# A change to a kernel

A Trainium2 kernel in raw Bass. Each change is traced through the code before it is run; then its result is given, and at the end why.

## The inputs

The reference program's inputs, by name, type and shape:

~~~text
x: float32 [8, 256, 160]
ctx_2048: float32 [8, 512, 256]
fside_S_0: float32 [256]
L0_xattn_Wq: float32 [160, 160]
L0_xattn_Wk: float32 [256, 160]
L0_xattn_Wv: float32 [256, 160]
L0_xattn_Wk_ip: float32 [256, 160]
L0_xattn_Wv_ip: float32 [256, 160]
L0_xattn_Wout: float32 [160, 160]
L0_xattn_bout: float32 [160]
L1_xattn_Wq: float32 [160, 160]
L1_xattn_Wk: float32 [160, 256]
L1_xattn_Wv: float32 [160, 256]
L1_xattn_Wk_ip: float32 [160, 256]
L1_xattn_Wv_ip: float32 [160, 256]
L1_xattn_Wo: float32 [160, 160]
L1_xattn_bo: float32 [160]
~~~

## The kernel

This version passes the check below. Parts that the changes do not touch are left out, as marked.

~~~python
from contextlib import ExitStack
import concourse.bass as bass
from concourse import mybir
F32 = mybir.dt.float32
BF16 = mybir.dt.bfloat16
ACT = mybir.ActivationFunctionType
ALU = mybir.AluOpType
AX = mybir.AxisListType.X
B, S, C, CD, L, T = 8, 256, 160, 256, 512, 77
H = 20
D = C // H
SCALE = float(D) ** -0.5
SEM_SCALE = 0.5
P = 128
LAYERS = 2
ITEMS = LAYERS * B
HG = 4
NG = H // HG
QT = S // P
KC = L // P
PARTS = 3
STACK = PARTS * PARTS * D
MROW = 96
MR = 2 * PARTS
KROWS = MROW + MR
RING = 10
FUSED = 4
VW = 32
IPC = 9
class Signal:
    def __init__(self, sem, per, unit=1):
        self.sem, self.per, self.unit = sem, per, unit
    def start(self, eng):
        eng.sem_inc(self.sem, self.per * self.unit)
    def at(self, turn, count):
        return turn * (self.per * self.unit) + (self.per + count) * self.unit
def build(nc, xT, ctxT, mask, wk_text, wk_ip, wv_text, wv_ip, wq, wo, bo,
          ident, key_kind, value_ones, den_pick, first_rows, out):
    k_stack = nc.dram_tensor("k_stack", (LAYERS, B, PARTS, PARTS, D * H, L), BF16, kind="Internal").ap()
    q_stack = nc.dram_tensor("q_stack", (LAYERS, B, PARTS, PARTS, D * H, S), BF16, kind="Internal").ap()
    sem_q_dram = nc.dram_tensor("sem_q_dram", (B, P, QT, L - T), F32, kind="Internal").ap()
    sem_k_dram = nc.dram_tensor("sem_k_dram", (B, P, PARTS, KC * S), BF16, kind="Internal").ap()
    sem_k32_dram = nc.dram_tensor("sem_k32_dram", (B, P, KC * S), F32, kind="Internal").ap()
    x1_dram = nc.dram_tensor("x1_dram", (B, C, S), F32, kind="Internal").ap()
    CT = C - P
    with ExitStack() as ctx:
        def sb(name, shape, dt=F32):
            return ctx.enter_context(nc.sbuf_tensor(name, shape, dt))
        def sem(name):
            return ctx.enter_context(nc.semaphore(name))
# ... lines 51 to 61 left out
        mask_sb = sb("mask_sb", [P, LAYERS, QT])
        ctx_sb = sb("ctx_sb", [P, 2, L])
        x_sb = sb("x_sb", [P, 2, S])
        kt32 = sb("kt32", [P, 2, T])
        qt32 = sb("qt32", [P, 2, S])
        gram = sb("gram", [T, L])
        e_txt = sb("e_txt", [P, QT, T])
        p_txt = sb("p_txt", [P, QT, T])
        pT_txt = sb("pT_txt", [T, S])
        stat = sb("stat", [P, 4, QT])
        ks = sb("ks", [P, NG, HG, L], BF16)
        qs = sb("qs", [P, NG, HG, S], BF16)
        vals = sb("vals", [P, LAYERS, B, KC + 1, C])
        vtile = sb("vtile", [P, NG, KC, HG, VW])
# ... lines 76 to 82 stand in the diff
        mrow = sb("mrow", [MR * HG, S], BF16)
        pv_sb = sb("pv_sb", [P, S])
        inv = sb("inv", [P, QT, HG, 2])
        inv_wide = sb("inv_wide", [P, QT, HG, VW])
        sem_k32 = sb("sem_k32", [P, KC * S])
        hs = sb("hs", [P, NG, S])
        res = sb("res", [P, 2, S])
        y_sb = sb("y_sb", [P, 2, S])
        q_parts = sb("q_parts", [P, PARTS, 2 * S], BF16)
        q_rest = sb("q_rest", [P, 2 * S])
        UNITS = ["k0", "krem", "q", "k1", "s0", "s1"]
        flat = probs[:, :, :].rearrange("p a b -> p (a b)")
        half = PARTS * L // 2
# ... lines 96 to 101 stand in the diff
        misc = ctx.enter_context(nc.psum_tensor("misc", [P, 512], F32))
        pbank = [sc[0][:, 0, :], sc[0][:, 1, :], sc[1][:, 0, :], sc[1][:, 1, :],
# ... lines 104 to 111 stand in the diff
        waited_dve = sem("waited_dve")
        ctx_in = Signal(sem("ctx_in"), 2, 16)
        x_in = Signal(sem("x_in"), 2, 16)
        products = Signal(sem("products"), 16)
        act_prep = Signal(sem("act_prep"), 20)
        dve_prep = Signal(sem("dve_prep"), 13)
        split_done = Signal(sem("split_done"), 12)
        unit_stored = [Signal(sem(f"stored_{u}"), k, 16) for u, k in zip(UNITS, (3, 6, 6, 3, 1, 1))]
        sem_q_stored = Signal(sem("sem_q_stored"), 1, 16)
        sem_k32_stored = Signal(sem("sem_k32_stored"), 1, 16)
        prep_signals = [ctx_in, x_in, products, act_prep, dve_prep, split_done, sem_q_stored, sem_k32_stored, *unit_stored]
        kq_in = [Signal(sem(f"kq_in{g}"), 2, 16) for g in range(NG)]
        a_ready = Signal(sem("a_ready"), 2 * H)
        a_taken = Signal(sem("a_taken"), 2 * H)
        m_split = Signal(sem("m_split"), 4 * NG)
        m_turned = Signal(sem("m_turned"), NG)
        m_row_out = Signal(sem("m_row_out"), NG)
        m_row_in = Signal(sem("m_row_in"), HG * NG, 16)
        s_ready = Signal(sem("s_ready"), H)
        probs_ready = Signal(sem("probs_ready"), H)
# ... lines 132 to 144 left out
        y_ready = Signal(sem("y_ready"), 2)
# ... lines 146 to 148 left out
        q1_rest = Signal(sem("q1_rest"), 1)
# ... lines 150 to 155 left out
        dma_signals = [ctx_in, x_in, *unit_stored, sem_q_stored, sem_k32_stored, *kq_in, m_row_in, sem_q_in, sem_k_in,
                       res_in, y_stored, q1_stored]
        N_WEIGHTS = 6 + 5 * LAYERS
        pe_job = {n: i + 1 for i, n in enumerate(
            ["k0", "krem", "q", "k1", "gram", "v0", "v1", "v2",
             "txt", "v3", "v4", "pT", "semq0", "semq1", "s0", "s1"])}
        act_job = {n: i + 1 for i, n in enumerate(
            ["k0_32", "k0_hi", "krem_32", "krem_hi", "q_32", "q_hi", "k1_hi", "gram", "v0", "v1", "v2",
             "e0", "e1", "v3", "v4", "pT", "s0_32", "s0_hi", "s1_32", "s1_hi"])}
        dve_job = {n: i + 1 for i, n in enumerate(
            ["k0_r", "krem_r", "q_r", "k1_r", "max", "nmax", "rsum", "p0", "p1", "semq0", "semq1",
             "s0_r", "s1_r"])}
        block = ctx.enter_context(nc.Block())
        def passes(item):
            def run(eng):
                for layer in range(LAYERS):
# ... lines 172 to 175 left out
                    item(n0 + B - 1, layer)
            return run
        def q1_here(n, layer):
            return (layer == 0 and not (isinstance(n, int) and n == 0)) or (isinstance(n, int) and n == B)
        def made(layer, j):
            return (2, 1, 4, 3)[j] if layer == 0 else j + 1
        def y_here(n):
            return not (isinstance(n, int) and n == 0)
        @block.sync
        def _(sp):
# ... lines 186 to 209 left out
            const(mask_sb[:, 0, :], mask)
            def store_batch(b, load_next):
                for u, name in enumerate(UNITS):
                    if name == "s0":
                        if load_next:
# ... lines 215 to 221 stand in the diff
                    if name in ("s0", "s1"):
# ... lines 223 to 229 stand in the diff
                            dst = k_stack[int(name[1]), b, r, :, 0:P, :]
                            sp.dma_start(dst.rearrange("i c k -> c i k"), src).then_inc(done, 16)
                        elif name == "krem":
                            for layer in range(LAYERS):
                                dst = k_stack[layer, b, r, :, P:C, :]
                                sp.dma_start(dst.rearrange("i c k -> c i k"),
                                             src[layer * CT:(layer + 1) * CT]).then_inc(done, 16)
                        else:
                            dst = q_stack[0, b, :, r, 0:P, :]
# ... lines 239 to 255 stand in the diff
                sp.dma_start(qs[0:STACK, g, :, :], q_stack[layer, b].rearrange(
                    "j i (d h) k -> (j i d) h k", d=D)[:, HG * g:HG * g + HG, :]).then_inc(kq_in[g].sem, 16)
            def load_sem_q(n, b):
                sp.dma_start(sem_q[:, :, :], sem_q_dram[b]).then_inc(sem_q_in.sem, 16)
            def m_rows(n, g):
# ... lines 261 to 270 stand in the diff
                edge = isinstance(n, int)
                last_of_layer = edge and b == B - 1
                nxt = None if edge and n == ITEMS - 1 else ((1, 0) if last_of_layer else (layer, b + 1))
                for g in range(NG):
                    if g == 0 and layer == 0:
# ... lines 276 to 278 left out
                        sp.dma_start(sem_k32[:, :], sem_k32_dram[b]).then_inc(sem_k_in.sem, 16)
                    if g >= 1 and nxt is not None:
                        sp.wait_ge(s_ready.sem, s_ready.at(n, HG * g))
                        if g == 1 and nxt[0] == 1:
                            sp.wait_ge(q1_stored.sem, q1_stored.at(nxt[1], 6))
                        load_kq(*nxt, g - 1)
# ... lines 285 to 293 stand in the diff
                        src = xT if layer == 0 else x1_dram
                        sp.dma_start(res[:, 0, :], src[b, 0:P, :]).then_inc(res_in.sem, 16)
                        sp.dma_start(res[0:CT, 1, :], src[b, P:C, :]).then_inc(res_in.sem, 16)
# ... lines 297 to 313 stand in the diff
                sp.dma_start(dst[0:P, :], y_sb[:, 0, :]).then_inc(y_stored.sem, 16)
                sp.dma_start(dst[P:C, :], y_sb[0:CT, 1, :]).then_inc(y_stored.sem, 16)
            passes(item)(sp)
            store_y(ITEMS - 1, 1)
            sp.wait_ge(y_stored.sem, y_stored.at(ITEMS - 1, 2))
        @block.gpsimd
# ... lines 320 to 330 stand in the diff
                    pool.wait_ge(unit_stored[u].sem, unit_stored[u].at(b, 0))
                    pool.sem_inc(waited_pool, 1)
# ... lines 333 to 336 left out
            def place_values(n, layer, b, g):
# ... lines 338 to 342 left out
                pool.tensor_copy(vtile[:, g, 0:1, :, 0:D], v(0, 1))
                pool.tensor_copy(vtile[:, g, :, :, IPC:IPC + D], v(1, KC + 1)).then_inc(v_placed.sem, 1)
# ... lines 345 to 362 left out
            def widen(n, layer, g):
# ... lines 364 to 366 left out
                shape = (P, QT, HG, IPC)
                pool.tensor_copy(inv_wide[:, :, :, 0:IPC], inv[:, :, :, 0:1].broadcast_to(shape))
                pool.tensor_tensor(inv_wide[:, :, :, IPC:2 * IPC], inv[:, :, :, 1:2].broadcast_to(shape),
                                   mask_sb[:, layer, :].rearrange("p (t a b) -> p t a b", a=1, b=1)
                                   .broadcast_to(shape), ALU.mult).then_inc(inv_widened.sem, 1)
            pool.wait_ge(weights_in, N_WEIGHTS * 16)
            for s in (act_prep,):
                pool.wait_ge(s.sem, s.at(B - 1, act_job["s1_hi"]))
            pool.wait_ge(kinds_in, 2 * H * 16)
            for g in range(NG - 1):
                place_values(0, 0, 0, g)
            split_max(0, 0)
            def item(n, layer):
                b = n - layer * B
                edge = isinstance(n, int)
                last_of_layer = edge and b == B - 1
                nxt = None if edge and n == ITEMS - 1 else ((1, 0) if last_of_layer else (layer, b + 1))
                for g in range(NG):
                    if g < NG - 1:
                        split_max(n, g + 1)
                    elif nxt is not None:
                        split_max(n + 1, 0)
                    if g == 0:
                        if not (edge and n == 0):
                            pool.wait_ge(pv_ready.sem, pv_ready.at(n, 0))
                        place_values(n, layer, b, NG - 1)
                    if g >= 2 and nxt is not None:
                        pool.wait_ge(pv_ready.sem, pv_ready.at(n, g - 1))
                        place_values(n + 1, *nxt, g - 2)
                    if g == NG - 1 and nxt is not None:
                        pool.wait_ge(pv_ready.sem, pv_ready.at(n, NG - 1))
                        place_values(n + 1, *nxt, NG - 2)
                    if g > 0:
# ... lines 400 to 406 stand in the diff
                        pool.tensor_copy(q_parts[:, 1, :], q_rest[:, :]).then_inc(q1_split.sem, 1)
                        pool.wait_ge(q1_split.sem, q1_split.at(n - 1, 1))
# ... lines 409 to 411 left out
            widen(ITEMS - 1, 1, NG - 1)
        @block.tensor
        def _(pe):
# ... lines 415 to 417 left out
            def free_bank(b, name):
                last = {"k0": ("a", "e1", 0), "krem": ("a", "v3", 0), "q": ("a", "v4", 0), "k1": ("a", "pT", 0),
                        "gram": ("d", "semq0", 0), "v0": ("d", "semq1", 0), "v1": ("d", "s0_r", 0),
                        "v2": ("d", "s1_r", 0), "txt": ("d", "k0_r", 1), "v3": ("d", "krem_r", 1),
                        "v4": ("d", "q_r", 1), "pT": ("d", "k1_r", 1), "semq0": ("a", "gram", 1),
                        "semq1": ("a", "v0", 1), "s0": ("a", "v1", 1), "s1": ("a", "v2", 1)}[name]
                sig, jobs = (act_prep, act_job) if last[0] == "a" else (dve_prep, dve_job)
                pe.wait_ge(sig.sem, sig.at(b, jobs[last[1]] - (0 if last[2] else sig.per)))
            def done(mm):
                mm.then_inc(products.sem, 1)
            pe.wait_ge(gram_zeroed, 1)
            with pe.Fori(0, B) as b:
                def keys(name, cols):
                    o = pbank[(pe_job[name] - 1) % 8]
                    free_bank(b, name)
                    for w, ks_ in ((wkt, slice(0, T)), (wki, slice(T, L))):
# ... lines 434 to 460 left out
                free_bank(b, "gram")
                for a in range(2):
                    mm = pe.matmul(pbank[4][0:T, T:L], ctx_sb[:, a, 0:T], ctx_sb[:, a, T:L],
# ... lines 464 to 468 left out
                pe.wait_ge(act_prep.sem, act_prep.at(b, act_job["q_32"]))
                for t in range(QT):
                    pe.matmul(pbank[0][:, t * T:(t + 1) * T], qt32[:, 0, t * P:(t + 1) * P], kt32[:, 0, :],
                              start=True, stop=False)
                    mm = pe.matmul(pbank[0][:, t * T:(t + 1) * T], qt32[0:CT, 1, t * P:(t + 1) * P],
# ... lines 474 to 477 left out
                free_bank(b, "pT")
                pe.wait_ge(dve_prep.sem, dve_prep.at(b, dve_job["p1"]))
                for t in range(QT):
                    mm = pe.transpose(pbank[3][0:T, t * P:(t + 1) * P], p_txt[:, t, :], id_f[:, :])
                done(mm)
                pe.wait_ge(act_prep.sem, act_prep.at(b, act_job["pT"]))
                for t in range(QT):
                    free_bank(b, f"semq{t}")
                    done(pe.matmul(pbank[4 + t][:, 0:L - T], pT_txt[:, t * P:(t + 1) * P], gram[:, T:L],
                                   start=True, stop=True))
                for h in range(2):
                    free_bank(b, f"s{h}")
                    for c in range(2):
                        k = 2 * h + c
# ... lines 492 to 499 stand in the diff
                    pe.wait_ge(kq_in[g].sem, kq_in[g].at(n, 2))
                j, t = divmod(i, QT)
                pe.wait_ge(a_taken.sem, a_taken.at(n, 2 * HG * g + i - 1))
                pe.matmul(bank[t][:, :], qs[0:MROW, g, j, t * P:(t + 1) * P], ks[0:MROW, g, j, :],
                          start=True, stop=True).then_inc(a_ready.sem, 1)
            def by_key(n, layer, g, j):
                h = HG * g + j
                o = sc[j % 2]
                here = layer == 0 and j % 2 == 0
                if made(layer, j) == 1:
                    pe.wait_ge(m_row_in.sem, m_row_in.at(n, HG * (g + 1)))
                if g == 0 and here and j == 0:
                    pe.wait_ge(sem_k_in.sem, sem_k_in.at(n, 2))
                if layer == 0 and j % 2:
                    pe.wait_ge(s_added.sem, s_added.at(n, 2 * g + j // 2))
                else:
                    pe.wait_ge(probs_ready.sem, probs_ready.at(n, h - 1))
                for half_ in range(2):
                    for c in range(2):
                        k = 2 * half_ + c
                        mm = pe.matmul(o[:, half_, c * S:(c + 1) * S], ks[0:KROWS, g, j, k * P:(k + 1) * P],
                                       qs[0:KROWS, g, j, :], start=(not here or c == 0), stop=not here,
                                       skip_group_check=here)
                    if here:
                        for i in range(PARTS):
                            mm = pe.matmul(o[:, half_, :], id_b[:, :], sem_k[:, i, half_ * L:(half_ + 1) * L],
                                           start=False, stop=(i == PARTS - 1), skip_group_check=True)
                mm.then_inc(s_ready.sem, 1)
            def times_values(n, g, chunks):
# ... lines 529 to 532 left out
                for c in chunks:
                    for j in range(HG):
                        mm = pe.matmul(pv_bank[VW * j:VW * (j + 1), 0:S], vtile[:, g, c, j, :],
                                       probs[:, (HG * g + j) % RING, c * S:(c + 1) * S],
                                       start=(c == 0), stop=(c == KC - 1))
                if KC - 1 in chunks:
                    mm.then_inc(pv_ready.sem, 1)
            def denominators(n, g):
                pe.wait_ge(pv_copied.sem, pv_copied.at(n, g + 1))
                for t in range(QT):
                    mm = pe.matmul(pv_bank[:, S + t * 2 * HG:S + (t + 1) * 2 * HG], pv_sb[:, t * P:(t + 1) * P],
                                   pick_sb[:, :], start=True, stop=True)
                mm.then_inc(den_ready.sem, 1)
            def turn_inverses(n, g):
                pe.wait_ge(inv_widened.sem, inv_widened.at(n, g + 1))
                for t in range(QT):
                    mm = pe.transpose(pv_bank[:, S + t * P:S + (t + 1) * P],
                                      inv_wide[:, t, :, :].rearrange("p h r -> p (h r)"), id_f[:, :])
                mm.then_inc(scale_ready.sem, 1)
            def turn_max(n, g):
                pe.wait_ge(m_split.sem, m_split.at(n, 4 * (g + 1)))
                pe.wait_ge(m_row_out.sem, m_row_out.at(n, g))
                for t in range(QT):
                    mm = pe.transpose(misc[0:MR * HG, :].bitcast(BF16)[:, t * P:(t + 1) * P],
                                      mpart[:, t, :, :, :].rearrange("p a b c -> p (a b c)"), id_b[:, :])
                mm.then_inc(m_turned.sem, 1)
# ... lines 559 to 565 stand in the diff
                    mm = pe.matmul(misc[0:c1 - c0, m * S:(m + 1) * S], wo_sb[:, layer, g, c0:c1],
                                   hs[:, g, :], start=(g == 0), stop=(g == NG - 1))
                if 2 * NG - 1 in steps:
# ... lines 569 to 575 stand in the diff
                    mm = pe.matmul(o, wq_sb[0:CT, 1, 1, m * P:(m + 1) * P], y_sb[0:CT, 1, :],
                                   start=False, stop=True)
                mm.then_inc(q1_mm.sem, 1)
# ... lines 579 to 584 stand in the diff
                final = edge and n == ITEMS - 1
                heads = (1, 0, 3, 2) if layer == 0 else (0, 1, 2, 3)
                for g in range(NG):
                    ahead = (n, g + 2) if g + 2 < NG else (None if final else (n + 1, g + 2 - NG))
                    before = (n, g - 1) if g > 0 else (None if edge and n == 0 else (n - 1, NG - 1))
                    def a(i):
                        if ahead is not None:
                            by_query(*ahead, i)
# ... lines 593 to 641 stand in the diff
            denominators(n, NG - 1)
            turn_inverses(n, NG - 1)
            pe.wait_ge(hs_ready.sem, hs_ready.at(n, NG))
            for m, (c0, c1) in enumerate(((0, P), (P, C))):
                for g in range(NG):
                    mm = pe.matmul(misc[0:c1 - c0, m * S:(m + 1) * S], wo_sb[:, 1, g, c0:c1],
# ... lines 648 to 650 left out
        def _(act):
# ... lines 652 to 655 left out
            with act.Fori(0, B) as b:
                def bank_of(name):
                    return pbank[(pe_job[name] - 1) % 8]
                def copy(name, dst, src, **kw):
                    return act.activation(dst, src, kw.pop("func", ACT.Copy), **kw).then_inc(act_prep.sem, 1)
                def high_part(u):
                    act.wait_ge(unit_stored[u].sem, unit_stored[u].at(b, 0))
                    copy("hi", parts[u][:, 0, :], bank_of(UNITS[u]))
                def values(i):
                    act.wait_ge(products.sem, products.at(b, pe_job[f"v{i}"]))
                    keep = {"scale": rows_sb[:, i:i + 1]} if i < 2 else {}
                    copy("v", vals[:, :, bass.ds(b, 1), i, :].rearrange("p l a c -> p (l a) c"),
                         bank_of(f"v{i}")[:, 0:LAYERS * C].rearrange("p (l c) -> p l c", l=LAYERS), **keep)
                act.wait_ge(products.sem, products.at(b, pe_job["k0"]))
                copy("k32", kt32[:, 0, :], bank_of("k0")[:, 0:T])
                high_part(0)
                act.wait_ge(products.sem, products.at(b, pe_job["krem"]))
                copy("k32", kt32[0:CT, 1, :], bank_of("krem")[0:CT, 0:T])
                high_part(1)
                act.wait_ge(products.sem, products.at(b, pe_job["q"]))
                copy("q32", qt32[:, :, :].rearrange("p a s -> p (a s)"), bank_of("q"))
# ... lines 677 to 679 left out
                act.wait_ge(products.sem, products.at(b, pe_job["gram"]))
                copy("gram", gram[:, T:L], bank_of("gram")[0:T, T:L], scale=SEM_SCALE)
                for i in range(3):
                    values(i)
                act.wait_ge(dve_prep.sem, dve_prep.at(b, dve_job["nmax"]))
                for t in range(QT):
                    copy("e", e_txt[:, t, :], bank_of("txt")[:, t * T:(t + 1) * T], func=ACT.Exp,
# ... lines 687 to 689 left out
                act.wait_ge(products.sem, products.at(b, pe_job["pT"]))
                copy("pT", pT_txt[:, :], bank_of("pT")[0:T, 0:S])
# ... lines 692 to 700 stand in the diff
                h = HG * g + j
                if layer == 0 and j % 2:
# ... lines 703 to 709 left out
            def take_m_rows(n, g):
                act.wait_ge(m_turned.sem, m_turned.at(n, g + 1))
                act.wait_ge(m_row_in.sem, m_row_in.at(n, HG * g))
                act.activation(mrow[:, :], misc[0:MR * HG, :].bitcast(BF16)[:, 0:S], ACT.Copy)\
                    .then_inc(m_row_out.sem, 1)
            def copy_pv(n, g):
                act.wait_ge(pv_ready.sem, pv_ready.at(n, g + 1))
                act.wait_ge(hs_ready.sem, hs_ready.at(n, g))
                act.activation(pv_sb[:, :], pv_bank[:, 0:S], ACT.Copy).then_inc(pv_copied.sem, 1)
            take_m_rows(0, 0)
            def item(n, layer):
# ... lines 721 to 738 stand in the diff
            passes(item)(act)
            copy_pv(ITEMS - 1, NG - 1)
        @block.vector
# ... lines 742 to 747 stand in the diff
                    return pbank[(pe_job[name] - 1) % 8]
                def take_rest(u):
                    name = UNITS[u]
                    dve.wait_ge(act_prep.sem, act_prep.at(b, act_job[name + "_hi"]))
                    dve.wait_ge(split_done.sem, split_done.at(b, 2 * u + 2 - split_done.per))
                    dve.tensor_tensor(rest[u], bank_of(name), parts[u][:, 0, :], ALU.subtract)\
                        .then_inc(dve_prep.sem, 1)
# ... lines 755 to 757 left out
                dve.tensor_reduce(stat[:, 0, :], bank_of("txt")[:, 0:QT * T].rearrange("p (t k) -> p t k", t=QT),
                                  AX, ALU.max).then_inc(dve_prep.sem, 1)
                dve.wait_ge(dve_prep.sem, dve_prep.at(b, dve_job["max"]))
                dve.tensor_scalar(stat[:, 1, :], stat[:, 0, :], -SCALE, None, ALU.mult).then_inc(dve_prep.sem, 1)
                dve.wait_ge(act_prep.sem, act_prep.at(b, act_job["e1"]))
                dve.reciprocal(stat[:, 3, :], stat[:, 2, :]).then_inc(dve_prep.sem, 1)
                dve.wait_ge(dve_prep.sem, dve_prep.at(b, dve_job["rsum"]))
                for t in range(QT):
                    dve.tensor_scalar(p_txt[:, t, :], e_txt[:, t, :], stat[:, 3, t:t + 1], None, ALU.mult)\
                        .then_inc(dve_prep.sem, 1)
# ... lines 768 to 774 stand in the diff
                j, t = divmod(i, QT)
                if layer == 0 and g == 0 and i == 0:
# ... lines 777 to 779 left out
                dve.tensor_reduce(mx[:, g, t, 0, j:j + 1], bank[t][:, 0:T], AX, ALU.max)
# ... lines 781 to 787 stand in the diff
                    dve.tensor_reduce(mx[:, g, t, 1, j:j + 1], bank[t][:, T:L], AX, ALU.max)\
                        .then_inc(a_taken.sem, 1)
            def invert(n, g):
                dve.wait_ge(den_ready.sem, den_ready.at(n, g + 1))
                dve.wait_ge(inv_widened.sem, inv_widened.at(n, g))
                dve.reciprocal(inv[:, :, :, :].rearrange("p t h k -> p (t h k)"),
                               pv_bank[:, S:S + QT * 2 * HG]).then_inc(inv_ready.sem, 1)
            def normalise(n, g):
                dve.wait_ge(scale_ready.sem, scale_ready.at(n, g + 1))
                dve.tensor_tensor(hs[:, g, :], pv_sb[:, :], pv_bank[:, S:2 * S], ALU.mult)\
# ... lines 798 to 803 stand in the diff
                dve.wait_ge(pv_ready.sem, pv_ready.at(n, (h - RING) // HG + 1))
                dve.tensor_tensor(probs[:, h % RING, :], sc[1][:, :, :].rearrange("p a b -> p (a b)"),
                                  sem_k32[:, :], ALU.add).then_inc(s_added.sem, 1)
            def finish(n, layer):
                dve.wait_ge(y_mm.sem, y_mm.at(n, 1))
                dve.wait_ge(res_in.sem, res_in.at(n, 2))
                dve.wait_ge(y_stored.sem, y_stored.at(n, 0))
                for m, rows in enumerate((P, CT)):
# ... lines 812 to 817 stand in the diff
            def item(n, layer):
                edge = isinstance(n, int)
                final = edge and n == ITEMS - 1
                next_layer = 1 if edge and n == B - 1 else layer
                for g in range(NG):
                    ahead = (n, layer, g + 2) if g + 2 < NG else (None if final else (n + 1, next_layer, g + 2 - NG))
                    before = (n, g - 1) if g > 0 else (None if edge and n == 0 else (n - 1, NG - 1))
                    def a(*which):
                        for i in which:
                            if ahead is not None:
                                maxima(*ahead, i)
                    a(0)
                    if layer == 0:
                        add_semantic(n, g, 1)
# ... lines 832 to 846 stand in the diff
                            .then_inc(q1_rest.sem, 1)
            passes(item)(dve)
            invert(ITEMS - 1, NG - 1)
            normalise(ITEMS - 1, NG - 1)
            finish(ITEMS - 1, 1)
def kernel(x, ctx_2048, fside_S_0, L0_xattn_Wq, L0_xattn_Wk, L0_xattn_Wv, L0_xattn_Wk_ip, L0_xattn_Wv_ip,
           L0_xattn_Wout, L0_xattn_bout, L1_xattn_Wq, L1_xattn_Wk, L1_xattn_Wv, L1_xattn_Wk_ip,
           L1_xattn_Wv_ip, L1_xattn_Wo, L1_xattn_bo):
    import numpy as np
    import concourse.bacc as bacc
    from concourse.bass_utils import run_bass_kernel_spmd
    f = np.float32
    def dims_first(w):
        return np.asarray(w).reshape(w.shape[0], H, D).transpose(0, 2, 1).reshape(w.shape[0], C)
    def side_by_side(w0, w1):
        w0, w1 = dims_first(w0), dims_first(w1)
        pad = np.zeros((CD, 3 * P - 2 * C), f)
        return np.concatenate([w0[:, :P], w1[:, :P], w0[:, P:], w1[:, P:], pad], axis=1)
    def by_value_rows(w):
        rows = np.zeros((NG, HG, VW, C), f)
        w = np.asarray(w).reshape(NG, HG, D, C)
# ... lines 868 to 870 left out
    wq = np.zeros((LAYERS, C, 2 * P), f)
    wq[0, :, :C] = dims_first(L0_xattn_Wq)
    wq[1, :, :C] = dims_first(np.asarray(L1_xattn_Wq).T)
    kind = np.zeros((MR, L), f)
    kind[:PARTS, :T] = -1
    kind[PARTS:, T:] = -1
    ones = np.zeros((P, KC, VW), f)
    ones[:T, 0, D] = 1
    ones[T:, 0, IPC + D] = 1
    ones[:, 1:, IPC + D] = 1
    den_pick = np.zeros((P, HG, 2), f)
# ... lines 882 to 884 left out
    first_rows = np.zeros((P, 2), f)
    first_rows[:T, 0] = 1
    first_rows[T:, 1] = 1
    arrays = {
        "xT": np.asarray(x).transpose(0, 2, 1),
        "ctxT": np.asarray(ctx_2048).transpose(0, 2, 1),
        "mask": np.asarray(fside_S_0).reshape(QT, P).T,
        "wk_text": side_by_side(L0_xattn_Wk, np.asarray(L1_xattn_Wk).T),
        "wk_ip": side_by_side(L0_xattn_Wk_ip, np.asarray(L1_xattn_Wk_ip).T),
        "wv_text": np.concatenate([np.asarray(L0_xattn_Wv), np.asarray(L1_xattn_Wv).T], axis=1),
        "wv_ip": np.concatenate([np.asarray(L0_xattn_Wv_ip), np.asarray(L1_xattn_Wv_ip).T], axis=1),
        "wq": wq,
# ... lines 897 to 904 stand in the diff
    arrays = {k: np.ascontiguousarray(v) for k, v in arrays.items()}
    nc = bacc.Bacc("TRN2", target_bir_lowering=False, num_devices=1)
    args = [nc.dram_tensor(k, v.shape, mybir.dt.from_np(v.dtype), kind="ExternalInput").ap()
            for k, v in arrays.items()]
    out = nc.dram_tensor("out", (B, C, S), F32, kind="ExternalOutput").ap()
    build(nc, *args, out)
    r = run_bass_kernel_spmd(nc, [arrays], core_ids=[0])
    return np.ascontiguousarray(r.results[0]["out"].transpose(0, 2, 1))
~~~

## The check

Each version is built for the chip and then run in the instruction-level simulator with its race detector on. The run must end, and the outputs must be finite and agree with the reference within bounds. A version can fail by a data race, a semaphore race, a deadlock, NaN or inf, wrong values, a read of memory that it has not written, or a refusal by the build. The simulator fills memory that was never written with NaN and refuses most reads of bytes that still belong to an earlier tile.

## Change 1, to the kernel above

~~~diff
--- before.py
+++ after.py
@@ -76,7 +76,7 @@
         probs = sb("probs", [P, RING, KC * S])
         sem_q = sb("sem_q", [P, QT, L - T])
         sem_k = sb("sem_k", [P, PARTS, KC * S], BF16)
-        fused = sb("fused", [P, FUSED, L - T], BF16)
+        fused = sb("fused", [P, FUSED * (L - T)], BF16)
         mx = sb("mx", [P, NG, QT, 2, HG])
         mres = sb("mres", [P, QT, 2, HG])
         mpart = sb("mpart", [P, QT, 2, PARTS, HG], BF16)
@@ -96,6 +96,8 @@
         parts = [flat[:, u * half:(u + 1) * half].bitcast(BF16).rearrange("p (a b) -> p a b", a=PARTS)
                  for u in range(6)]
         rest = [flat[:, 6 * half + u * L:6 * half + (u + 1) * L] for u in range(6)]
+        sem_k32_out = flat[:, 6 * (half + L):6 * (half + L) + KC * S]
+        sem_q_out = fused[:, :].bitcast(F32).rearrange("p (t k) -> p t k", t=QT)
         bank = [ctx.enter_context(nc.psum_tensor(f"bank{i}", [P, 512], F32)) for i in range(2)]
         sc = [ctx.enter_context(nc.psum_tensor(f"by_key{i}", [P, 2, 512], F32)) for i in range(2)]
         pv_bank = ctx.enter_context(nc.psum_tensor("pv_bank", [P, 512], F32))
@@ -104,8 +106,9 @@
                  bank[0][:, :], bank[1][:, :], pv_bank[:, :], misc[:, :]]
         keys_in = sem("keys_in")
         weights_in = sem("weights_in")
-        init_done = sem("init_done")
+        zeroed = sem("zeroed")
         gram_zeroed = sem("gram_zeroed")
+        pool_init = sem("pool_init")
         kinds_in = sem("kinds_in")
         id_b_ready = sem("id_b_ready")
         waited_pool = sem("waited_pool")
@@ -215,7 +218,7 @@
                             sp.wait_ge(products.sem, products.at(b, pe_job["v4"]))
                             load_batch(b + 1)
                         sp.wait_ge(dve_prep.sem, dve_prep.at(b, dve_job["semq1"]))
-                        sp.dma_start(sem_q_dram[b], sem_q[:, :, :]).then_inc(sem_q_stored.sem, 16)
+                        sp.dma_start(sem_q_dram[b], sem_q_out).then_inc(sem_q_stored.sem, 16)
                     sp.wait_ge(split_done.sem, split_done.at(b, 2 * u + 2))
                     done = unit_stored[u].sem
                     src = parts[u]
@@ -223,7 +226,7 @@
                         h = int(name[1])
                         sp.dma_start(sem_k_dram[b, :, :, h * L:(h + 1) * L], src).then_inc(done, 16)
                         if name == "s1":
-                            sp.dma_start(sem_k32_dram[b], sem_k32[:, :]).then_inc(sem_k32_stored.sem, 16)
+                            sp.dma_start(sem_k32_dram[b], sem_k32_out).then_inc(sem_k32_stored.sem, 16)
                         continue
                     for r in range(PARTS):
                         if name in ("k0", "k1"):
@@ -239,17 +242,6 @@
                             sp.dma_start(dst.rearrange("j c k -> c j k"), src[:, :, 0:S]).then_inc(done, 16)
                             dst = q_stack[0, b, :, r, P:C, :]
                             sp.dma_start(dst.rearrange("j c k -> c j k"), src[0:CT, :, S:2 * S]).then_inc(done, 16)
-            with sp.Fori(0, B - 1) as b:
-                store_batch(b, True)
-            store_batch(B - 1, False)
-            sp.wait_ge(init_done, 4)
-            for g in range(NG):
-                for j in range(HG):
-                    sp.dma_start(ks[MROW:KROWS, g, j, :], key_kind).then_inc(kinds_in, 16)
-                    sp.dma_start(vtile[:, g, :, j, :], value_ones).then_inc(kinds_in, 16)
-            for s in (*unit_stored, sem_q_stored, sem_k32_stored):
-                sp.wait_ge(s.sem, s.at(B - 1, s.per))
-            sp.wait_ge(kinds_in, 2 * H * 16)
             def load_kq(layer, b, g):
                 sp.dma_start(ks[0:STACK, g, :, :], k_stack[layer, b].rearrange(
                     "j i (d h) k -> (j i d) h k", d=D)[:, HG * g:HG * g + HG, :]).then_inc(kq_in[g].sem, 16)
@@ -261,10 +253,22 @@
                 sp.wait_ge(m_row_out.sem, m_row_out.at(n, g + 1))
                 for j in range(HG):
                     sp.dma_start(qs[MROW:KROWS, g, j, :], mrow[j:MR * HG:HG, :]).then_inc(m_row_in.sem, 16)
+            sp.wait_ge(zeroed, 2)
+            sp.dma_start(ks[MROW:KROWS, :, :, :].rearrange("r g j k -> r (g j k)"), key_kind).then_inc(kinds_in, 16)
             for g in range(NG):
-                if g == 0:
-                    load_sem_q(0, 0)
+                sp.dma_start(vtile[:, g, :, :, :], value_ones).then_inc(kinds_in, 16)
+            store_batch(0, True)
+            for s in (*unit_stored, sem_q_stored, sem_k32_stored):
+                sp.wait_ge(s.sem, s.at(0, s.per))
+            for g in range(NG - 1):
                 load_kq(0, 0, g)
+            load_sem_q(0, 0)
+            with sp.Fori(1, B - 1) as b:
+                store_batch(b, True)
+            store_batch(B - 1, False)
+            for s in (*unit_stored, sem_q_stored, sem_k32_stored):
+                sp.wait_ge(s.sem, s.at(B - 1, s.per))
+            load_kq(0, 0, NG - 1)
             m_rows(0, 0)
             def item(n, layer):
                 b = n - layer * B
@@ -285,9 +289,13 @@
                     elif g == 0 and not (edge and n == 0):
                         sp.wait_ge(s_ready.sem, s_ready.at(n, 0))
                         load_kq(layer, b, NG - 1)
-                    if g == 1 and y_here(n):
+                    if g == 2 and y_here(n):
                         store_y(n - 1, 0 if edge and n == B else layer)
-                    if g == 2:
+                    if g < NG - 1:
+                        m_rows(n, g + 1)
+                    elif nxt is not None:
+                        m_rows(n + 1, 0)
+                    if g == 3:
                         sp.wait_ge(y_ready.sem, y_ready.at(n, 0))
                         if layer == 1:
                             sp.wait_ge(y_stored.sem, y_stored.at(b, 2))
@@ -297,17 +305,13 @@
                     if g == 3 and layer == 0 and not last_of_layer:
                         sp.wait_ge(a_taken.sem, a_taken.at(n, 2 * H))
                         load_sem_q(n + 1, b + 1)
-                    if g == 3 and q1_here(n, layer):
+                    if g == 4 and q1_here(n, layer):
                         sp.wait_ge(q1_split.sem, q1_split.at(n - 1, 2))
                         for r in range(PARTS):
                             sp.dma_start(q_stack[1, n - 1, :, r, 0:P, :].rearrange("j c k -> c j k"),
                                          q_parts[:, :, 0:S]).then_inc(q1_stored.sem, 16)
                             sp.dma_start(q_stack[1, n - 1, :, r, P:C, :].rearrange("j c k -> c j k"),
                                          q_parts[0:CT, :, S:2 * S]).then_inc(q1_stored.sem, 16)
-                    if g < NG - 1:
-                        m_rows(n, g + 1)
-                    elif nxt is not None:
-                        m_rows(n + 1, 0)
             def store_y(n, layer):
                 sp.wait_ge(y_ready.sem, y_ready.at(n, 2))
                 dst = (x1_dram if layer == 0 else out)[n - layer * B]
@@ -320,11 +324,8 @@
         def _(pool):
             for s in pool_signals:
                 s.start(pool)
-            pool.memset(mask_sb[:, 1, :], 1.0).then_inc(init_done, 1)
-            pool.memset(gram[:, 0:T], 0.0).then_inc(gram_zeroed, 1)
-            pool.memset(ks[:, :, :, :], 0.0).then_inc(init_done, 1)
-            pool.memset(qs[:, :, :, :], 0.0).then_inc(init_done, 1)
-            pool.memset(inv_wide[:, :, :, :], 0.0).then_inc(init_done, 1)
+            pool.memset(mask_sb[:, 1, :], 1.0).then_inc(pool_init, 1)
+            pool.memset(inv_wide[:, :, :, :], 0.0).then_inc(pool_init, 1)
             with pool.Fori(0, B) as b:
                 for u, name in enumerate(UNITS):
                     pool.wait_ge(dve_prep.sem, dve_prep.at(b, dve_job[name + "_r"]))
@@ -400,7 +401,7 @@
                         widen(n, layer, g - 1)
                     elif not (edge and n == 0):
                         widen(n - 1, 0 if edge and n == B else layer, NG - 1)
-                    if g == 1 and q1_here(n, layer):
+                    if g == 3 and q1_here(n, layer):
                         pool.wait_ge(q1_rest.sem, q1_rest.at(n - 1, 1))
                         pool.wait_ge(q1_stored.sem, q1_stored.at(n - 1, 0))
                         pool.sem_inc(waited_pool, 1)
@@ -492,8 +493,8 @@
                         mm = pe.matmul(pbank[6 + h][:, c * S:(c + 1) * S], gram[:, k * P:(k + 1) * P],
                                        pT_txt[:, :], start=True, stop=True)
                     done(mm)
-            pe.wait_ge(dve_prep.sem, dve_prep.at(B - 1, dve_prep.per))
-            pe.wait_ge(act_prep.sem, act_prep.at(B - 1, act_prep.per))
+            pe.wait_ge(dve_prep.sem, dve_prep.at(B - 1, dve_job["semq1"]))
+            pe.wait_ge(act_prep.sem, act_prep.at(B - 1, act_job["pT"]))
             pe.wait_ge(id_b_ready, 1)
             def by_query(n, g, i):
                 if i == 0:
@@ -559,7 +560,7 @@
             def project_out(n, layer, steps):
                 if 0 in steps:
                     pe.wait_ge(hs_ready.sem, hs_ready.at(n, NG))
-                    pe.wait_ge(m_row_out.sem, m_row_out.at(n + 1, 2))
+                    pe.wait_ge(m_row_out.sem, m_row_out.at(n + 1, 3))
                 for step in steps:
                     m, g = divmod(step, NG)
                     c0, c1 = ((0, P), (P, C))[m]
@@ -569,7 +570,7 @@
                     mm.then_inc(y_mm.sem, 1)
             def project_q1(n):
                 pe.wait_ge(y_ready.sem, y_ready.at(n, 2))
-                pe.wait_ge(m_row_out.sem, m_row_out.at(n + 1, 3))
+                pe.wait_ge(m_row_out.sem, m_row_out.at(n + 1, 4))
                 for m in range(2):
                     o = misc[:, m * S:(m + 1) * S]
                     pe.matmul(o, wq_sb[:, 1, 0, m * P:(m + 1) * P], y_sb[:, 0, :], start=True, stop=False)
@@ -579,6 +580,7 @@
             for g in range(2):
                 for i in range(QT * HG):
                     by_query(0, g, i)
+            pe.wait_ge(dve_prep.sem, dve_prep.at(B - 1, dve_prep.per))
             turn_max(0, 0)
             def item(n, layer):
                 edge = isinstance(n, int)
@@ -593,49 +595,52 @@
                     def values(*chunks):
                         if before:
                             times_values(*before, chunks)
-                    if g == 0:
-                        a(0)
+                    def turn():
+                        if g == 2 and y_here(n):
+                            pe.wait_ge(y_ready.sem, y_ready.at(n - 1, 2))
+                        if g == 3 and q1_here(n, layer):
+                            pe.wait_ge(q1_rest.sem, q1_rest.at(n - 1, 1))
+                        if g < NG - 1:
+                            turn_max(n, g + 1)
+                        elif not final:
+                            turn_max(n + 1, 0)
+                    def out_steps(*steps):
+                        if g == 1 and y_here(n):
+                            project_out(n - 1, 0 if edge and n == B else layer, steps)
+                    by_key(n, layer, g, heads[0])
+                    a(0)
+                    if g == 0 and layer == 0:
+                        turn()
                         values(0, 1)
                         a(1)
                         values(2, 3)
-                        by_key(n, layer, g, heads[0])
+                        by_key(n, layer, g, heads[1])
                         a(2)
-                        by_key(n, layer, g, heads[1])
                     else:
-                        by_key(n, layer, g, heads[0])
-                        a(0)
                         by_key(n, layer, g, heads[1])
                         a(1)
+                        turn()
                         values(0, 1)
                         a(2)
+                        out_steps(0, 1)
                         values(2, 3)
                     a(3)
-                    if g < NG - 1:
-                        if g == 1 and y_here(n):
-                            pe.wait_ge(y_ready.sem, y_ready.at(n - 1, 2))
-                        if g == 2 and q1_here(n, layer):
-                            pe.wait_ge(q1_rest.sem, q1_rest.at(n - 1, 1))
-                        turn_max(n, g + 1)
-                    elif not final:
-                        turn_max(n + 1, 0)
+                    out_steps(2, 3)
                     by_key(n, layer, g, heads[2])
                     a(4)
+                    out_steps(4, 5)
                     if before:
                         denominators(*before)
+                    if g == 2 and q1_here(n, layer):
+                        project_q1(n - 1)
                     by_key(n, layer, g, heads[3])
                     a(5)
+                    out_steps(6, 7)
+                    a(6)
+                    out_steps(8, 9)
+                    a(7)
                     if before:
                         turn_inverses(*before)
-                    a(6)
-                    if g == 0 and y_here(n):
-                        out_layer = 0 if edge and n == B else layer
-                        project_out(n - 1, out_layer, range(0, NG))
-                        a(7)
-                        project_out(n - 1, out_layer, range(NG, 2 * NG))
-                    else:
-                        a(7)
-                    if g == 1 and q1_here(n, layer):
-                        project_q1(n - 1)
             passes(item)(pe)
             n = ITEMS - 1
             times_values(n, NG - 1, range(KC))
@@ -692,9 +697,9 @@
                 for h in range(2):
                     act.wait_ge(products.sem, products.at(b, pe_job[f"s{h}"]))
                     act.wait_ge(sem_k32_stored.sem, sem_k32_stored.at(b, 0))
-                    copy("s32", sem_k32[:, h * L:(h + 1) * L], bank_of(f"s{h}"))
+                    copy("s32", sem_k32_out[:, h * L:(h + 1) * L], bank_of(f"s{h}"))
                     high_part(4 + h)
-            for s in unit_stored:
+            for s in (*unit_stored, sem_k32_stored):
                 act.wait_ge(s.sem, s.at(B - 1, s.per))
             act.wait_ge(split_done.sem, split_done.at(B - 1, split_done.per))
             def exponentials(n, layer, g, j):
@@ -721,18 +726,18 @@
                 edge = isinstance(n, int)
                 for g in range(NG):
                     exponentials(n, layer, g, 0)
+                    if g < NG - 1:
+                        take_m_rows(n, g + 1)
+                    elif not (edge and n == ITEMS - 1):
+                        take_m_rows(n + 1, 0)
                     exponentials(n, layer, g, 1)
                     if g > 0:
                         copy_pv(n, g - 1)
                     elif not (edge and n == 0):
                         copy_pv(n - 1, NG - 1)
-                    if g < NG - 1:
-                        take_m_rows(n, g + 1)
-                    elif not (edge and n == ITEMS - 1):
-                        take_m_rows(n + 1, 0)
                     exponentials(n, layer, g, 2)
                     exponentials(n, layer, g, 3)
-                    if g == 1 and q1_here(n, layer):
+                    if g == 2 and q1_here(n, layer):
                         act.wait_ge(q1_mm.sem, q1_mm.at(n - 1, 1))
                         act.wait_ge(q1_stored.sem, q1_stored.at(n - 1, 0))
                         act.activation(q_parts[:, 0, :], misc[:, :], ACT.Copy).then_inc(q1_hi.sem, 1)
@@ -742,6 +747,9 @@
         def _(dve):
             for s in dve_signals:
                 s.start(dve)
+            dve.memset(gram[:, 0:T], 0.0).then_inc(gram_zeroed, 1)
+            for t in (ks, qs):
+                dve.memset(t[:, :, :, :].rearrange("p g j k -> p (g j k)").bitcast(F32), 0.0).then_inc(zeroed, 1)
             dve.wait_ge(weights_in, N_WEIGHTS * 16)
             with dve.Fori(0, B) as b:
                 def bank_of(name):
@@ -768,7 +776,7 @@
                 dve.wait_ge(sem_q_stored.sem, sem_q_stored.at(b, 0))
                 for t in range(QT):
                     dve.wait_ge(products.sem, products.at(b, pe_job[f"semq{t}"]))
-                    dve.tensor_copy(sem_q[:, t, :], bank_of(f"semq{t}")[:, 0:L - T]).then_inc(dve_prep.sem, 1)
+                    dve.tensor_copy(sem_q_out[:, t, :], bank_of(f"semq{t}")[:, 0:L - T]).then_inc(dve_prep.sem, 1)
                 for u in range(4, 6):
                     take_rest(u)
             def maxima(n, layer, g, i):
@@ -781,7 +789,7 @@
                 if layer == 0:
                     dve.wait_ge(a_taken.sem, a_taken.at(n, i + 1 - FUSED))
                     dve.sem_inc(waited_dve, 1)
-                    dve.tensor_tensor_reduce(fused[:, i % FUSED, :], bank[t][:, T:L], sem_q[:, t, :], 1.0,
+                    dve.tensor_tensor_reduce(fused[:, i % FUSED * (L - T):(i % FUSED + 1) * (L - T)], bank[t][:, T:L], sem_q[:, t, :], 1.0,
                                              -3.0e38, ALU.add, ALU.max, mx[:, g, t, 1, j:j + 1])\
                         .then_inc(a_taken.sem, 1)
                 else:
@@ -798,6 +806,9 @@
                     .then_inc(hs_ready.sem, 1)
             def add_semantic(n, g, j):
                 h = HG * g + j
+                if g == 0 and j == 1 and isinstance(n, int) and n == 0:
+                    for s in (*unit_stored, sem_k32_stored):
+                        dve.wait_ge(s.sem, s.at(B - 1, s.per))
                 if g == 0 and j == 1:
                     dve.wait_ge(sem_k_in.sem, sem_k_in.at(n, 2))
                 dve.wait_ge(s_ready.sem, s_ready.at(n, HG * g + made(0, j)))
@@ -812,6 +823,7 @@
                     dve.scalar_tensor_tensor(out=y_sb[0:rows, m, :], in0=misc[0:rows, m * S:(m + 1) * S],
                                              scalar=bo_sb[0:rows, layer, m:m + 1], in1=res[0:rows, m, :],
                                              op0=ALU.add, op1=ALU.add).then_inc(y_ready.sem, 1)
+            dve.wait_ge(sem_q_stored.sem, sem_q_stored.at(B - 1, 1))
             for g in range(2):
                 for i in range(QT * HG):
                     maxima(0, 0, g, i)
@@ -832,15 +844,15 @@
                     a(1, 2, 3, 4)
                     if layer == 0:
                         add_semantic(n, g, 3)
+                    a(5)
                     if before:
                         invert(*before)
-                    a(5, 6)
+                    a(6, 7)
+                    if g == 1 and y_here(n):
+                        finish(n - 1, 0 if edge and n == B else layer)
                     if before:
                         normalise(*before)
-                    a(7)
-                    if g == 0 and y_here(n):
-                        finish(n - 1, 0 if edge and n == B else layer)
-                    if g == 1 and q1_here(n, layer):
+                    if g == 2 and q1_here(n, layer):
                         dve.wait_ge(q1_hi.sem, q1_hi.at(n - 1, 1))
                         dve.wait_ge(q1_split.sem, q1_split.at(n - 1, 0))
                         dve.tensor_tensor(q_rest[:, :], misc[:, :], q_parts[:, 0, :], ALU.subtract)\
@@ -897,8 +909,8 @@
         "wo": np.stack([by_value_rows(L0_xattn_Wout), by_value_rows(np.asarray(L1_xattn_Wo).T)]),
         "bo": np.stack([np.asarray(L0_xattn_bout), np.asarray(L1_xattn_bo)]),
         "ident": np.eye(P, dtype=f),
-        "key_kind": kind.astype(mybir.dt.np(BF16)),
-        "value_ones": ones,
+        "key_kind": np.tile(kind.astype(mybir.dt.np(BF16)), (1, H)),
+        "value_ones": np.repeat(ones[:, :, None], HG, axis=2),
         "den_pick": den_pick.reshape(P, 2 * HG),
         "first_rows": first_rows,
     }
~~~

### Trace

1. The diff, in order.
- `fused` becomes flat `[P, 1740]` bf16; new views are `sem_k32_out` in `probs` and `sem_q_out` in `fused`.
- `init_done` goes; `zeroed` and `pool_init` come.
- The SP stores of `sem_q_dram` and `sem_k32_dram` read the new views.
- The SP block after the batch loop is removed: 2 × 20 DMAs on `kinds_in`, its waits, and `init_done`. New: `zeroed` wait, one `key_kind` DMA, NG `value_ones` DMAs, batch 0 peeled, early `load_kq` and `load_sem_q`.
- `m_rows` is earlier in `item`; `store_y`, the residual load and the q1 stores move one group later.
- Pool: memsets of `gram`, `ks`, `qs` leave; q1 split moves to g == 3.
- PE: final prep waits narrowed, the full `dve_prep` wait put before `turn_max(0, 0)`; projections and turns rescheduled on `misc`.
- ACT: `sem_k32_out` written, extra stored wait, `take_m_rows` earlier.
- DVE: memsets, `sem_q_out`, extra waits, `finish` at g == 1, q1 rest at g == 2.
- Host: `key_kind` tiled to 6 × 10240, `value_ones` to (P, 4, 4, 32).

2. Do the views fit and are they legal? `half` = 3·512/2 = 768. Six parts end at 4608 and six rests at 7680. `sem_k32_out` is 7680 to 8704 of 10240 floats, disjoint from both. `fused` has 4·435 = 1740 bf16 = 870 fp32 = 2·435, which matches `"p (t k)"` with t = 2. The fused slices start at 0, 435, 870, 1305 elements, each aligned to 2 bytes; the Trainium skill's SBUF page asks only for element-size alignment. These close.

3. Are the new DMA shapes equal? `ks[96:102]` flattened is 6 × (5·4·512 = 10240), and `np.tile` of a 512-wide row by 20 gives 10240. `vtile[:, g]` is (128, 4, 4, 32), and `np.repeat(ones[:, :, None], 4, axis=2)` gives the same. The shapes agree.

4. Is the zeroing ordered before the DMAs into `ks`? DVE runs `memset` of `ks` and `qs`, each `.then_inc(zeroed, 1)`; SP runs `sp.wait_ge(zeroed, 2)` first. The memsets stand ahead of DVE's `weights_in` wait, so they do not depend on the batch loop. `gram[:, 0:T]` is guarded by `pe.wait_ge(gram_zeroed, 1)`; only the issuing engine differs.

5. Does the peeled batch 0 work? `store_batch(0, True)` issues `load_batch(1)` inside unit s0, so the other engines can go on. SP then waits `s.at(0, s.per)` for every store of batch 0, so `k_stack[0, 0]`, `q_stack[0, 0]` and `sem_q_dram[0]` have landed before `load_kq(0, 0, 0..3)` and `load_sem_q(0, 0)`. The Fori covers b = 1..6, then b = 7. `load_kq(0, 0, 4)` follows, so five groups are loaded once each. `sem_q` no longer receives prep results; those go to `sem_q_out`, so the early load meets no writer there.

6. May `sem_q_out` be overwritten by `maxima`? The layer-0 reduce writes `fused`. DVE first waits `sem_q_stored.at(B - 1, 1)`, so the last store has read it. Does batch b+1 overwrite it before its store? `dve.wait_ge(sem_q_stored.sem, sem_q_stored.at(b, 0))` closes that.

7. May `probs` be overwritten while `sem_k32_out` is being stored? ACT's list now includes `sem_k32_stored`, and `add_semantic` at n = 0 waits the same list at B − 1. Inside the loop, ACT waits `sem_k32_stored.at(b, 0)`. Closed.

8. Does the earlier start of PE collide on banks? `by_query` writes `bank[0]` and `bank[1]`, which are pbank 4 and 5. Their last prep users are semq0 and semq1, read by DVE; the wait on `dve_job["semq1"]` covers both. `misc` is pbank 7, last used by s1; `dve_prep.per` is waited before `turn_max(0, 0)`, and s1_r itself waits for ACT's `s1_hi`. Closed.

9. Which waits use `kinds_in`, and does the new count meet them? Before, SP ran `for g in range(NG): for j in range(HG)` with two DMAs per trip: 5·4·2 = 40 DMAs, 40·16 = 640 = `2 * H * 16`. After: one `key_kind` DMA gives 16, and five `value_ones` DMAs give 80. The total is 96.

10. SP's own `sp.wait_ge(kinds_in, 2 * H * 16)` was removed with the block. Pool holds another: `pool.wait_ge(kinds_in, 2 * H * 16)`, printed directly before `for g in range(NG - 1): place_values(0, 0, 0, g)`. Does any hunk alter it? The Pool hunks cover old lines 320–330 and 400–406. The first changes the offset from +4 to +1, and the next starts at 400 against 401, so nothing between them moves. The line stays and asks for 640. Could left-out lines add the missing 544? Those lines are unchanged, and the old printed DMAs already supplied exactly 640; the printed code names no other `kinds_in` increment.

11. What does Pool's stop hold up? The wait is reached after Pool waits for `act_prep` of batch 7, on every schedule. Pool then never runs `split_max(0, 0)`, so `m_split` does not rise. PE's `turn_max(0, 0)` waits `m_split.at(0, 4)`; ACT's `take_m_rows(0, 0)` waits `m_turned`; SP's `m_rows(0, 0)` waits `m_row_out`. DVE fills its first maxima for groups 0 and 1 and item 0's first one or so, then stops at waits on PE such as `s_ready`. All five engines stand still.

12. Does some race come earlier? The increment of `pool_init` has no printed wait, which leaves the ordering of the memset of `inv_wide` against `widen`'s copies on Pool as a question. `widen` lies after the blocked wait and is never reached. The rescheduled `misc` uses `project_out`, `finish` and `project_q1` belong to later groups and items, also after the stop. Nothing in the batch phase was found unordered in steps 4 to 8.

13. Weighing: the `kinds_in` shortfall, 96 against 640, is certain on every schedule and comes before any of the reordered main loop can matter. The possible `inv_wide` ordering question ranks behind it, unreached. The forecast is a hang: Pool waits for ever on `kinds_in`, and PE, ACT, SP and DVE wait behind it.

Verdict before the run: it deadlocks (chance of passing: 3 in 100).

### Result

The version deadlocked.

~~~text
DeadlockException: Deadlock detected!
simulate(): machine quiescent with 6 timeline(s) still parked — deadlock:
  The program has branches, so an instruction said to be still to come may never run.
  Core 0: PL is stuck at I-1035 (EventSemaphore, just before kernel.py:344): kinds_in (Sem105) is 96 and must be >= 640. Everything found on this core that adds to it has run; SP I-101 (DMACopy, kernel.py:259) is the last in program order.
  Core 0: PE is stuck at I-2115 (EventSemaphore, just before kernel.py:557): m_split (Sem130) is 20 and must be >= 24. PL I-1050 (TensorCopy, kernel.py:356) would add 1, but comes 13 instructions after I-1035, where PL is stuck; 119 more instructions would add to it.
  Core 0: SP is stuck at I-362 (DMACopy, kernel.py:255): m_row_out (Sem132) is 5 and must be >= 6. ACT I-4906 (Activation, kernel.py:718) would add 1, but comes 1 instruction after I-4905, where ACT is stuck; 29 more instructions would add to it.
  Core 0: ACT is stuck at I-4905 (EventSemaphore, just before kernel.py:718): m_turned (Sem131) is 5 and must be >= 6. PE I-2117 (Matmult, kernel.py:557) would add 1, but comes 2 instructions after I-2115, where PE is stuck; 29 more instructions would add to it.
  Core 0: DVE is stuck at I-5800 (TensorReduce, kernel.py:788): a_ready (Sem128) is 56 and must be >= 57. PE I-2126 (Matmult, kernel.py:504) would add 1, but comes 9 instructions after I-2115, where PE is stuck; 223 more instructions would add to it.
~~~

## Trying a fix

Steps 9 and 10 found this: PL's `kinds_in` is 96 where 640 is demanded, and every increment has run. The wait must ask for `(1 + NG) * 16`. The same slip dropped the wait for Pool's initial memsets: nothing awaits `pool_init`, so a wait for 2 joins it.

~~~diff
--- before.py
+++ after.py
@@ -374,5 +374,6 @@
             for s in (act_prep,):
                 pool.wait_ge(s.sem, s.at(B - 1, act_job["s1_hi"]))
-            pool.wait_ge(kinds_in, 2 * H * 16)
+            pool.wait_ge(pool_init, 2)
+            pool.wait_ge(kinds_in, (1 + NG) * 16)
             for g in range(NG - 1):
                 place_values(0, 0, 0, g)
~~~

One `key_kind` DMA and five `value_ones` DMAs give exactly 96, so Pool passes and `m_split` can reach 24. Both memsets come earlier on Pool, so the wait for 2 is met. The risk is a race or deadlock in the rescheduled `misc` work that the hang hid; its printed waits appear consistent, but left-out lines limit certainty. Chance of passing: 88 in 100.

The patched version passed the check.

The run confirms the cure: with Pool's wait asking for what the six DMAs supply, the program ends and passes the check; the patched version was not run on a chip. The merged DMAs stay as the change made them, and `kinds_in` still guards both constants. `pool.wait_ge(pool_init, 2)` is extra to the deadlock. Its need is not proven; the pass shows only that it does no harm here.

## Why change 1 failed

The deciding rule comes from the code and the message: a wait above the sum of all increments never passes. Before the change, SP's and Pool's waits both asked for exactly what SP's DMAs supplied, and that match protected these lines. A chip would hang too (not run); the Trainium skill's "Debugging Trainium Hangs" lists unsatisfiable semaphore waits as a cause.

The trace in hindsight. Steps 9 and 10 decided it. Step 11 has a false detail: DVE "fills its first maxima for groups 0 and 1 and item 0's first one or so, then stops at waits on PE such as `s_ready`". It finished exactly 16 maxima and is stuck on item 0's first, at `a_ready` 56 of 57 (start 40, plus 16). Step 12's question about `pool_init` and `inv_wide` was never reached by the failing run. The name is new with the change, so no unchanged left-out line can wait for it.

To carry over. When a change merges or splits DMAs that raise a semaphore, recount the total of all increments and compare it with every remaining wait on that semaphore, on every engine, including waits that the diff does not show.
